# A change to a kernel

A Trainium2 kernel in raw Bass. Each change is traced through the code before it is run; then its result is given, and at the end why.

## The inputs

From the reference program:

~~~python
kernel_name = 'mk_adaln_d1_jaxref_r8_97f226'
~~~

The reference program's inputs, by name, type and shape:

~~~text
L0_attn_x: float32 [4, 1024, 128]
L0_attn_W_Q: float32 [128, 128]
L0_attn_W_KV: float32 [128, 256]
L0_attn_W1: float32 [128, 128]
L0_attn_b1: float32 [128]
L0_attn_W2: float32 [128, 128]
L0_attn_b2: float32 [128]
L0_ffn_w_router: float32 [8, 128]
L0_ffn_W1: float32 [8, 512, 128]
L0_ffn_b1: float32 [8, 512]
L0_ffn_W2: float32 [8, 128, 512]
L0_ffn_b2: float32 [8, 128]
L0_ffn_Ws1: float32 [512, 128]
L0_ffn_bs1: float32 [512]
L0_ffn_Ws2: float32 [128, 512]
L0_ffn_bs2: float32 [128]
L0_c: float32 [4, 128]
L0_wmod: float32 [128, 768]
~~~

## The kernel

This version passes the check below. Parts that the changes do not touch are left out, as marked.

~~~python
from contextlib import ExitStack
import concourse.bass as bass
from concourse import mybir
ACT = mybir.ActivationFunctionType
ALU = mybir.AluOpType
F32 = mybir.dt.float32
BF16 = mybir.dt.bfloat16
F32R = mybir.dt.float32r
I32 = mybir.dt.int32
AX_X = mybir.AxisListType.X
P = 128
B, S, D = 4, 1024, 128
STEPS = P // B
CH = S // STEPS
E, F = 8, 512
FT = F // P
GRP = 4
NG = CH // GRP
TOK = GRP * P
LR = 0.001
KAPPA = LR * 2.0 / (B * D)
# ... lines 22 to 28 stand in the diff
        ctx.enter_context(nc.allow_non_contiguous_dma(reason="small transposed operands"))
        def sb(name, shape, dt=F32):
            return ctx.enter_context(nc.sbuf_tensor(name, shape, dt))
        def sem(name):
            return ctx.enter_context(nc.semaphore(name))
        bank = [ctx.enter_context(nc.psum_tensor(f"bank{i}", [P, 512], F32)) for i in range(8)]
# ... lines 35 to 49 left out
        ident = sb("ident", [P, P])
        identb = sb("identb", [P, P], BF16)
        before = sb("before", [P, P])
        mk = sb("mk", [P, P])
        mkh = sb("mkh", [P, P])
        ones = sb("ones", [P, P])
        onesb = sb("onesb", [P, 1], BF16)
# ... lines 57 to 60 left out
        W1 = sb("W1", [P, D])
        W2 = sb("W2", [P, D])
# ... lines 63 to 79 left out
        class LayerNorm:
            def __init__(self, tag, shift):
# ... lines 82 to 86 left out
                self.tr = sem(f"{tag}_tr")
                self.copied = sem(f"{tag}_copied")
            def vector_stats(self, dve):
# ... lines 90 to 97 left out
                link(dve.tensor_tensor(tmp[:, :], me, mo, ALU.subtract))
# ... lines 99 to 104 left out
            def vector(self, dve):
# ... lines 106 to 116 left out
                with dve.Fori(0, NG // 2) as pair:
                    g = pair * 2
                    for k in range(2):
                        dve.wait_ge(self.tr, g + k + 1)
                        for j in range(GRP):
                            c = (g + k) * GRP + j
                            dve.tensor_scalar(hstage[:, k, j, :], xr[:, c, :], mean[:, bass.ts(c, 1)], rstd[:, bass.ts(c, 1)],
                                              ALU.subtract, ALU.mult).then_inc(self.norm, 1)
            def transpose(self, pe, g, k):
                pe.wait_ge(self.norm, (g + k + 1) * GRP)
                pe.wait_ge(self.copied, g + k + 1)
                for j in range(GRP):
                    t = pe.transpose(bank[k][:, j * P:(j + 1) * P], hstage[:, k, j, :], ident[:, :])
                t.then_inc(self.tr, 1)
            def scalar(self, act):
# ... lines 132 to 136 left out
                with act.Fori(0, NG // 2) as pair:
                    g = pair * 2
                    for k in range(2):
                        act.wait_ge(self.tr, g + k + 3)
# ... lines 141 to 147 left out
        with ExitStack() as stack, block() as blk:
# ... lines 149 to 160 left out
            def _(sp):
# ... lines 162 to 166 left out
                for e in range(E + 1):
                    w1s, w2s = (e_w1[e], e_w2[e]) if e < E else (s_w1, s_w2)
                    if e >= N_W:
                        sp.wait_ge(wt_ready, 2 * (e - N_W + 1))
                    sp.dma_start(w1n[:, e % N_W, :, :], w1s.rearrange("(n p) d -> p n d", p=P)).then_inc(s_w[e % N_W], 16)
                    sp.dma_start(w2n[:, e % N_W, :], w2s).then_inc(s_w[e % N_W], 16)
                sp.dma_start(wrT[:, :], w_router.rearrange("e d -> d e")).then_inc(s_b, 16)
                for e in range(E + 1):
                    src = e_b1[e] if e < E else s_b1
                    sp.dma_start(eb1[:, e, :], src.rearrange("(n p) -> p n", p=P)).then_inc(s_b, 16)
                sp.dma_start(bs2T[:, :], s_b2.rearrange("(d o) -> d o", o=1)).then_inc(s_b, 16)
                sp.dma_start(b2T[:, :], e_b2.rearrange("e d -> d e")).then_inc(s_b, 16)
                sp.wait_ge(s_b, 16 * (E + 4))
            @blk.gpsimd
            def _(pool):
                nc.gpsimd.memset(ones[:, :], 1.0)
                nc.gpsimd.memset(onesb[:, :], 1.0)
                nc.gpsimd.memset(hT[:, CH:CH + 2, :], 0.0)
            @blk.scalar
            def _(act):
                for dst, src in ((condT[:, :], cond.rearrange("b d -> d b")), (wmod[:, :], w_mod),
                                 (ident[:, :], ident_in), (before[:, :], before_in),
                                 (wq[:, :], w_q), (wkv[:, :], w_kv), (W1[:, :], w1), (W2[:, :], w2),
# ... lines 190 to 195 left out
                nc.scalar.copy(scB[:, :, :], scT[:, :].unsqueeze(2).broadcast_to([P, B, STEPS])).then_inc(sc_ready, 1)
                ln1.scalar(act)
                for e in range(E + 1):
                    for m, hi in enumerate((w1H, w2H)):
                        act.wait_ge(wt_ready, 2 * e + m + 1)
                        nc.scalar.copy(hi[:, e, :, :].rearrange("p n d -> p (n d)"),
                                       bank[WB[2 * (e % 2) + m]][:, :]).then_inc(w_hi, 1)
            @blk.tensor
            def _(pe):
# ... lines 205 to 211 left out
                pe.transpose(bank[2][:, 2 * P:3 * P], W2[:, :], ident[:, :])
                pe.transpose(bank[2][:, 3 * P:4 * P], wq[:, :], ident[:, :]).then_inc(mod_ready, 1)
                pe.sem_inc(ln1.tr, 2)
# ... lines 215 to 217 left out
                for e in range(E + 1):
                    pe.wait_ge(s_w[e % N_W], 32 * (e // N_W + 1))
                    for m in range(2):
                        if e >= 2:
                            pe.wait_ge(wt_copied, 2 * e - 3 + m)
                        for n in range(FT):
                            src = w2n[:, e % N_W, n * P:(n + 1) * P] if m else w1n[:, e % N_W, n, :]
                            t = pe.transpose(bank[WB[2 * (e % 2) + m]][:, n * P:(n + 1) * P], src, ident[:, :])
                        t.then_inc(wt_ready, 1)
            @blk.vector
            def _(dve):
# ... lines 229 to 242 left out
                dve.tensor_copy(identb[:, :], ident[:, :])
                dve.tensor_reduce(selc[:, :], ident[0:3 * E, 0:3 * E].rearrange("k (m e) -> k e m", m=3),
# ... lines 245 to 247 left out
                dve.tensor_scalar(mk[:, :], before[:, :], -KAPPA, None, ALU.mult)
# ... lines 249 to 265 left out
                for e in range(E + 1):
                    for m, (hi, lo) in enumerate(((w1H, w1L), (w2H, w2L))):
                        dve.wait_ge(w_hi, 2 * e + m + 1)
                        dve.tensor_tensor(lo[:, e, :, :].rearrange("p n d -> p (n d)"), bank[WB[2 * (e % 2) + m]][:, :],
                                          hi[:, e, :, :].rearrange("p n d -> p (n d)").bitcast(F32), ALU.subtract).then_inc(wt_copied, 1)
        scan_stack = ExitStack()
        psb = phase(scan_stack)
        RING = 4
        kv = [psb(f"kv{i}", [P, 2 * P]) for i in range(RING)]
# ... lines 275 to 288 stand in the diff
        chd = psb("chd", [P, 4, P])
# ... lines 290 to 302 stand in the diff
            q_kv, q_kvc, q_kg, q_krow, q_G, q_cast = (sem(f"q_{n}") for n in "kv kvc kg krow G cast".split())
            chk_done, chk_step = sem("chk_done"), sem("chk_step")
            @blk.tensor
            def _(pe):
                def mm(dst, lhs, rhs, start, stop):
                    return pe.matmul(dst, lhs, rhs, start=start, stop=stop, skip_group_check=True)
                def q_proj(q):
                    mm(LD[:, 0:P], wkv[:, 0:D], hT[:, q, :], True, True)
                    mm(LD[:, P:2 * P], wkv[:, D:2 * D], hT[:, q, :], True, True).then_inc(q_kv, 1)
                def q_gram(r):
                    pe.transpose(LD[:, 2 * P:3 * P], kv[r][:, 0:P], ident[:, :])
                    mm(LD[:, 3 * P:4 * P], kv[r][:, 0:P], kv[r][:, 0:P], True, True).then_inc(q_kg, 1)
                def l_upd1(m, r):
                    pe.wait_ge(l_g, 2 * m)
# ... lines 317 to 327 stand in the diff
                    if not first:
                        pe.wait_ge(l_erow, 4 * m)
                    mm(LA[:, 0:P], W1L[:, :], kTb[r][:, :], True, True).then_inc(l_z, 1)
                def l_z1(m, r):
                    pe.wait_ge(l_erow, 4 * m + 2)
                    mm(LA[:, 0:P], W1L[:, :], kTb[r][:, :], True, False)
                    pe.wait_ge(l_g, 2 * m + 1)
                    mm(LA[:, 0:P], gL[0][:, :], Gb[r][:, :], False, True).then_inc(l_z, 1)
                def l_gram_(m, j):
                    pe.wait_ge(l_a, 2 * m + j + 1)
                    if j == 0:
                        pe.wait_ge(l_W2, 3 * m + 3)
                    else:
# ... lines 341 to 354 stand in the diff
                    pe.transpose(LBb[:, 0:P], aL[:, :], identb[:, :])
                    pe.transpose(LBb[:, P:2 * P], tL[:, :], identb[:, :]).then_inc(l_T, 1)
                def l_etr_a(m, j):
                    pe.wait_ge(l_ea, 2 * m + j + 1)
                    pe.transpose(LAb[:, 0:P], eL[:, :], identb[:, :]).then_inc(l_etr, 1)
# ... lines 360 to 370 stand in the diff
                        pe.wait_ge(q_kvc, m + 2)
                    mm(LD[:, 0:P], eL[:, :], W2TL[:, :], j == 0, True).then_inc(l_f, 1)
                def l_etr_b():
                    pe.transpose(LAb[:, 0:P], eL[:, :], identb[:, :]).then_inc(l_etr, 1)
# ... lines 375 to 429 stand in the diff
                    mm(HF[:, 0:P], krow[r][:, :], gH[0][:, :], True, True)
                    mm(HF[:, P:P + 1], gH[0][:, :], ones[:, 0:1], True, True).then_inc(h_U1, 1)
# ... lines 432 to 439 stand in the diff
                q_gram(0)
                pe.wait_ge(q_G, 1)
                q_proj(1)
                pe.wait_ge(q_kvc, 2)
                q_gram(1)
                l_z0(0, 0, first=True)
                l_gram_(0, 0)
                l_y0(0, first=True)
                l_rows(0, 0)
                l_etr_a(0, 0)
# ... lines 450 to 454 left out
                l_z1(0, 0)
                l_gram_(0, 1)
                l_y1(0)
                l_rows(0, 1)
                l_etr_a(0, 1)
                l_fc(0)
                l_y_again(0, 1)
                l_fb(0, 1)
                l_etr_b()
                l_ee()
                with pe.Fori(0, CH // RING) as ring:
                    for r in range(RING):
# ... lines 467 to 525 stand in the diff
                    act.wait_ge(q_kv, q + 1)
                    nc.scalar.copy(kv[r][:, :], LD[:, 0:2 * P]).then_inc(q_kvc, 1)
                def q_rows(q, r):
                    act.wait_ge(q_kg, q + 1)
                    nc.scalar.copy(krow[r][:, :], LD[:, 2 * P:3 * P]).then_inc(q_krow, 1)
                def l_at(m, j):
                    if j == 0:
                        act.wait_ge(l_b1, 2 * m + 2)
# ... lines 534 to 549 stand in the diff
                    act.wait_ge(h_z, N_H * c + i + 1)
# ... lines 551 to 558 stand in the diff
                    act.wait_ge(h_etr, N_H * c + i + 1)
                    nc.scalar.copy(erowH[i % 2][:, :], HG[:, 0:P]).then_inc(h_erow, 1)
                nc.scalar.preload_act_table_set("silu_and_others")
                q_copy(0, 0)
                q_rows(0, 0)
# ... lines 564 to 576 stand in the diff
                        m, t = c + 1, (r + 2) % RING
                        h_at(c, 0)
# ... lines 579 to 599 stand in the diff
                    return dve.scalar_tensor_tensor(out=dst, in0=a, scalar=s, in1=b, op0=o0, op1=o1)
                def q_G_(q, r):
                    dve.wait_ge(q_krow, q + 1)
                    stt(G[r][:, :], LD[:, 3 * P:4 * P], 1.0, mkh[:, :], ALU.add, ALU.mult).then_inc(q_G, 1)
                def l_new1(m):
# ... lines 605 to 607 left out
                    stt(W1L[:, :], LD[:, 0:P], -KAPPA / 2, W1[:, :], ALU.mult, ALU.add).then_inc(l_W1, 1)
                    stt(b1L[:, :], LD[:, P:P + 1], -KAPPA / 2, b1c[:, :], ALU.mult, ALU.add).then_inc(l_b1, 1)
                    stt(b1hL[:, :], LD[:, P:P + 1], -KAPPA / 4, b1h[:, :], ALU.mult, ALU.add).then_inc(l_b1, 1)
                def l_new2(m):
                    dve.wait_ge(l_U2, m)
                    dve.wait_ge(h_W2, 3 * m)
                    stt(W2L[:, :], LB[:, 0:P], -KAPPA, W2[:, :], ALU.mult, ALU.add).then_inc(l_W2, 1)
                    stt(W2TL[:, :], LB[:, P:2 * P], -KAPPA, W2T[:, :], ALU.mult, ALU.add).then_inc(l_W2, 1)
# ... lines 616 to 622 stand in the diff
                    dve.wait_ge(l_ya, 2 * m + j + 1)
                    stt(eL[:, :], LC[:, 0:P], b2L[:, 0:1], kv[r][:, P:2 * P], ALU.add, ALU.subtract).then_inc(l_ea, 1)
                def l_e2(m, r, j):
                    dve.wait_ge(l_yb, 2 * m + j + 1)
# ... lines 627 to 658 stand in the diff
                    dve.wait_ge(h_sp, N_H * c + i + 1)
                    dve.wait_ge(h_f, N_H * c + i + 1)
                    dve.tensor_tensor(gH[i % 2][:, :], HF[:, 0:P], spH[:, :], ALU.mult).then_inc(h_g, 1)
                def h_new1(c):
                    dve.wait_ge(h_U1, c + 1)
                    for w, u, s, done in ((W1[:, :], HF[:, 0:P], -KAPPA / 2, h_W1), (b1c[:, :], HF[:, P:P + 1], -KAPPA / 2, h_b1),
                                          (b1h[:, :], HF[:, P:P + 1], -KAPPA / 4, h_b1)):
                        stt(w, u, s, w, ALU.mult, ALU.add).then_inc(done, 1)
                def h_new2(c):
                    dve.wait_ge(h_U2, c + 1)
                    for w, u in ((W2[:, :], HG[:, 0:P]), (W2T[:, :], HG[:, P:2 * P]), (b2c[:, :], HG[:, 2 * P:2 * P + 1])):
                        stt(w, u, -KAPPA, w, ALU.mult, ALU.add).then_inc(h_W2, 1)
                dve.tensor_copy(W1L[:, :], W1[:, :]).then_inc(l_W1, 1)
                for dst, src in ((b1L, b1c), (b1hL, b1h)):
                    dve.tensor_copy(dst[:, :], src[:, :]).then_inc(l_b1, 1)
                for dst, src in ((W2L, W2), (W2TL, W2T), (b2L, b2c)):
                    dve.tensor_copy(dst[:, :], src[:, :]).then_inc(l_W2, 1)
                dve.sem_inc(h_W1, 1)
                dve.sem_inc(h_b1, 2)
                dve.sem_inc(h_W2, 3)
                q_G_(0, 0)
                q_G_(1, 1)
                for j in range(2):
                    l_Ga(0, j)
                    l_e1(0, 0, j)
                    l_u_(0, j)
                    l_sp_(0, j)
                    l_e2(0, 0, j)
                    l_g_(0, j)
                    l_Ge(0, j)
                with dve.Fori(0, CH // RING) as ring:
                    for r in range(RING):
                        c = ring * RING + r
# ... lines 692 to 731 stand in the diff
                    pool.wait_ge(q_G, q + 1)
# ... lines 733 to 743 stand in the diff
                    pool.tensor_tensor(chd[:, 0, :], gH[0][:, :], gH[1][:, :], ALU.subtract).then_inc(chk_step, 1)
                    pool.tensor_tensor(chd[:, 1, :], gH[0][:, :], gH[0][:, :], ALU.mult).then_inc(chk_step, 1)
                    pool.wait_ge(h_erow, N_H * c + N_H)
                    pool.tensor_tensor(chd[:, 2, :], erowH[0][:, :], erowH[1][:, :], ALU.subtract).then_inc(chk_step, 1)
                    pool.tensor_tensor(chd[:, 3, :], erowH[0][:, :], erowH[0][:, :], ALU.mult).then_inc(chk_done, 1)
# ... lines 749 to 753 left out
                    flat = chk[:, :, :].rearrange("p a b -> p (a b)")
                    pool.tensor_tensor(flat, flat, chd[:, :, :].rearrange("p a b -> p (a b)"), ALU.add).then_inc(chk_step, 1)
                nc.gpsimd.memset(chk[:, :, :], 0.0).then_inc(chk_step, 1)
                pool.wait_ge(chk_step, 1)
# ... lines 758 to 769 stand in the diff
        count = psb("count", [1, 1], I32)
        with block() as blk:
            sums_ready, holds_step, total_ready, count_ready = sem("sums_ready"), sem("holds_step"), sem("total_ready"), sem("count_ready")
            @blk.vector
            def _(dve):
                dve.tensor_reduce(sums[:, :], chk[:, :, :], AX_X, ALU.add).then_inc(sums_ready, 1)
                dve.wait_ge(sums_ready, 1)
                for n in range(2):
                    dve.scalar_tensor_tensor(out=holds[:, 2 * n:2 * n + 1], in0=sums[:, 2 * n + 1:2 * n + 2], scalar=TOL * TOL,
# ... lines 779 to 786 left out
            def _(pe):
                pe.wait_ge(holds_step, 4)
                pe.matmul(bank[0][0:1, 0:4], ones[:, 0:1], holds[:, :], start=True, stop=True).then_inc(total_ready, 1)
# ... lines 790 to 793 left out
        with block() as blk:
            s_again, w2t_again, w2t_copied = sem("s_again"), sem("w2t_again"), sem("w2t_copied")
            k_step, kc_step, z_step, a_step, t_step = (sem(f"{n}_step") for n in ("k", "kc", "z", "a", "t"))
            y_step, e_step, u_step, sp_step, f_step = (sem(f"{n}_step") for n in ("y", "e", "u", "sp", "f"))
# ... lines 798 to 806 left out
            def _(sp):
                with sp.If(holding(sp) < 4 * P):
                    for dst, src in ((W1[:, :], w1), (W2[:, :], w2), (b1c[:, :], b1.rearrange("(d o) -> d o", o=1)),
                                     (b2c[:, :], b2.rearrange("(d o) -> d o", o=1))):
                        sp.dma_start(dst, src).then_inc(s_again, 16)
            @blk.tensor
            def _(pe):
                with pe.If(holding(pe) < 4 * P):
                    pe.wait_ge(s_again, 64)
                    pe.transpose(bank[0][:, 0:P], W2[:, :], ident[:, :]).then_inc(w2t_again, 1)
                    def step(c, j, n):
# ... lines 818 to 822 left out
                        pe.matmul(bank[1][:, 0:B], W1[:, :], k4[:, 0:B], start=True, stop=True).then_inc(z_step, 1)
                        pe.wait_ge(a_step, n + 1)
                        pe.matmul(bank[2][:, 0:B], W2[:, :], a4[:, :], start=True, stop=True).then_inc(y_step, 1)
# ... lines 826 to 828 left out
                        for m, src in enumerate((k4[:, 0:B], a4[:, :], e4[:, :], g4[:, :])):
                            t = pe.transpose(bank[4][0:B, m * P:(m + 1) * P], src, ident[:, :])
# ... lines 831 to 838 left out
            def _(act):
                with act.If(holding(act) < 4 * P):
                    def step(c, j, n):
                        act.wait_ge(k_step, n + 1)
                        nc.scalar.copy(k4[:, :], bank[0][:, 0:2 * B]).then_inc(kc_step, 1)
# ... lines 844 to 849 left out
            def _(dve):
                with dve.If(holding(dve) < 4 * P):
# ... lines 852 to 856 left out
                    def step(c, j, n):
                        dve.wait_ge(y_step, n + 1)
                        dve.scalar_tensor_tensor(out=e4[:, :], in0=bank[2][:, 0:B], scalar=b2c[:, 0:1], in1=k4[:, B:2 * B],
                                                 op0=ALU.add, op1=ALU.subtract).then_inc(e_step, 1)
# ... lines 861 to 864 left out
                        dve.scalar_tensor_tensor(out=sp4[:, :], in0=a4[:, :], scalar=1.0, in1=u4[:, :],
                                                 op0=ALU.add, op1=ALU.subtract).then_inc(sp_step, 1)
# ... lines 867 to 884 left out
        with ExitStack() as stack, block() as blk:
# ... lines 886 to 896 left out
            def _(pe):
                pe.matmul(bank[7][:, 0:D], wqT[:, :], W1[:, :], start=True, stop=True).then_inc(wz_ready, 1)
                pe.wait_ge(d_ready, 1)
                pe.matmul(bank[6][:, 0:D], ones[:, :], diag[:, :], start=True, stop=True).then_inc(b_ready, 1)
# ... lines 901 to 923 left out
            def _(act):
                act.wait_ge(wz_ready, 1)
                nc.scalar.copy(wz[:, :], bank[7][:, 0:D]).then_inc(wz_copied, 1)
# ... lines 927 to 936 left out
            def _(dve):
                dve.tensor_scalar(diag[:, :], ident[:, :], b2c[:, 0:1], None, ALU.mult).then_inc(d_ready, 1)
# ... lines 939 to 961 left out
        with ExitStack() as stack, block() as blk:
# ... lines 963 to 971 left out
            def _(pe):
# ... lines 973 to 978 left out
                pe.sem_inc(ln2.tr, 2)
# ... lines 980 to 985 left out
            def _(act):
                ln2.scalar(act)
                act.wait_ge(lg_ready, 1)
                nc.scalar.copy(logits[:, :, :].rearrange("p c e -> p (c e)"), bank[2][:, 0:CH * E]).then_inc(lg_copied, 1)
# ... lines 990 to 1024 left out
        with ExitStack() as stack, block() as blk:
# ... lines 1026 to 1043 left out
            HB, YB, GB, TB = (0, 1, 2, 3), (4, 5), 6, 7
# ... lines 1045 to 1062 left out
            def _(pe):
# ... lines 1064 to 1084 left out
                def gates_turn(g):
                    pe.wait_ge(gst_ready, g + 1)
                    for j in range(GRP):
                        tr = pe.transpose(bankb[TB][0:3 * E, j * P:(j + 1) * P], gst[:, j, :], identb[:, :])
                    tr.then_inc(gt_ready, 1)
                def result_turn(g, k):
                    pe.wait_ge(acc_ready, E * (g + 1) + ACC0)
                    for j in range(GRP):
                        tr = pe.transpose(bank[TB][:, j * P:(j + 1) * P], acc[k][:, j * P:(j + 1) * P], ident[:, :])
                    tr.then_inc(f_ready, 1)
# ... lines 1095 to 1113 left out
            def _(act):
# ... lines 1115 to 1121 left out
                def gates_turned(g, k):
                    act.wait_ge(gt_ready, g + 1)
                    nc.scalar.copy(gT[k][:, :], bankb[TB][0:3 * E, 0:TOK]).then_inc(gT_ready, 1)
# ... lines 1125 to 1130 left out
                def step(p, i, first, last):
# ... lines 1132 to 1134 left out
                    if e:
                        act.wait_ge(gb_ready, r + 1)
                        act.wait_ge(p_ready, t - 1 + P0)
                        nc.scalar.copy(gbs[(e - 1) % 2][:, :], bank[GB][:, :]).then_inc(gbs_ready, 1)
# ... lines 1139 to 1142 left out
            def _(dve):
                def prepare(g, k):
# ... lines 1145 to 1150 left out
                    dve.tensor_tensor(hgL[k][:, :], hg, hgH[k][:, :].bitcast(F32), ALU.subtract).then_inc(hg_ready, 1)
                def split(p, i):
                    _, _, _, t, _ = where(p + i // N_IT, i % N_IT)
                    dve.wait_ge(y_ready, t - 1 + Y0)
                    for n in range(FT):
                        dve.wait_ge(x_ready, FT * t + n + 1 + X0)
                        dve.tensor_copy(hhH[i % 2][:, n, :], hx[n % 2][:, :]).then_inc(hi_ready, 1)
                        dve.wait_ge(hi_ready, FT * t + n + 1)
                        dve.tensor_tensor(hhL[i % 2][:, n, :], hx[n % 2][:, :], hhH[i % 2][:, n, :].bitcast(F32),
                                          ALU.subtract).then_inc(h_ready, 1)
# ... lines 1161 to 1235 left out
~~~

## The check

Each version is built for the chip and then run in the instruction-level simulator with its race detector on. The run must end, and the outputs must be finite and agree with the reference within bounds. A version can fail by a data race, a semaphore race, a deadlock, NaN or inf, wrong values, a read of memory that it has not written, or a refusal by the build. The simulator fills memory that was never written with NaN and refuses most reads of bytes that still belong to an earlier tile.

## Change 1, to the kernel above

~~~diff
--- before.py
+++ after.py
@@ -22,7 +22,7 @@
 SCALE = (1 + 2 / E) ** -0.5
 EPS = 1e-5
 N_H = 3
-TOL = 2.0 ** -11
+TOL = 2.0 ** -10
 def program(nc, x, w_q, w_kv, w1, b1, w2, b2, w_router, e_w1, e_b1, e_w2, e_b2,
             s_w1, s_b1, s_w2, s_b2, cond, w_mod, ident_in, before_in, out):
     with ExitStack() as ctx:
@@ -275,14 +275,12 @@
         krow = [psb(f"krow{i}", [P, P]) for i in range(RING)]
         G = [psb(f"G{i}", [P, P]) for i in range(RING)]
         kTb, krowb, Gb = ([psb(f"{n}{i}", [P, P], BF16) for i in range(RING)] for n in ("kTb", "krowb", "Gb"))
-        aH, tH, eH, GaH, GeH, arowH, uH, spH = (psb(n, [P, P]) for n in ("aH", "tH", "eH", "GaH", "GeH", "arowH", "uH", "spH"))
-        erowH, gH = ([psb(f"{n}{i}", [P, P]) for i in range(2)] for n in ("erowH", "gH"))
-        aL, tL, eL, GaL, GeL, arowL, erowLb, arowLb = (
-            psb(n, [P, P], BF16) for n in ("aL", "tL", "eL", "GaL", "GeL", "arowL", "erowLb", "arowLb"))
+        aH, tH, eH, GaH, GeH, uH, spH = (psb(n, [P, P]) for n in ("aH", "tH", "eH", "GaH", "GeH", "uH", "spH"))
+        arowH, erowH, gH = ([psb(f"{n}{i}", [P, P]) for i in range(2)] for n in ("arowH", "erowH", "gH"))
+        aL, tL, eL = (psb(n, [P, P], BF16) for n in ("aL", "tL", "eL"))
         uL, spL = psb("uL", [P, P]), psb("spL", [P, P])
-        erowL = [psb(f"erowL{i}", [P, P], BF16) for i in range(2)]
-        gL = [psb(f"gL{i}", [P, P], BF16) for i in range(2)]
-        arowX, erowX, GeX = (psb(n, [P, P]) for n in ("arowX", "erowX", "GeX"))
+        GaL, GeL, arowL, gL = ([psb(f"{n}{i}", [P, P], BF16) for i in range(2)] for n in ("GaL", "GeL", "arowL", "gL"))
+        erowL = [psb(f"erowL{i}", [P, P], BF16) for i in range(3)]
         W1L, W2L, W2TL = (psb(n, [P, P], BF16) for n in ("W1L", "W2L", "W2TL"))
         b1L, b1hL, b2L = (psb(n, [P, 1]) for n in ("b1L", "b1hL", "b2L"))
         chk = psb("chk", [P, 4, P])
@@ -290,13 +288,13 @@
         HZ, HY, HF, HG, LA, LB, LC, LD = (bank[i] for i in range(8))
         LAb, LBb = bankb[4], bankb[5]
         with block() as blk:
-            h_z, h_a, h_t, h_gram, h_GaM, h_y, h_e, h_tr, h_arow, h_u, h_sp, h_f, h_g, h_etr, h_erow = (
-                sem(f"h_{n}") for n in "z a t gram GaM y e tr arow u sp f g etr erow".split())
-            h_gE, h_GeM = sem("h_gE"), sem("h_GeM")
+            h_z, h_a, h_t, h_y, h_e, h_Ta, h_Tt, h_arow, h_u, h_sp, h_f, h_g, h_etr, h_erow = (
+                sem(f"h_{n}") for n in "z a t y e Ta Tt arow u sp f g etr erow".split())
+            h_gram, h_GaM, h_GeM = sem("h_gram"), sem("h_GaM"), sem("h_GeM")
             h_U1, h_W1, h_U2 = sem("h_U1"), sem("h_W1"), sem("h_U2")
             h_b1, h_W2 = sem("h_b1"), sem("h_W2")
-            l_z, l_a, l_t, l_gram, l_GaM, l_ya, l_ea, l_T, l_arow, l_u, l_sp, l_yb, l_eb, l_f, l_g, l_gE, l_GeM, l_cast = (
-                sem(f"l_{n}") for n in "z a t gram GaM ya ea T arow u sp yb eb f g gE GeM cast".split())
+            l_z, l_a, l_t, l_gram, l_GaM, l_ya, l_ea, l_T, l_arow, l_u, l_sp, l_yb, l_eb, l_f, l_g, l_gE, l_GeM = (
+                sem(f"l_{n}") for n in "z a t gram GaM ya ea T arow u sp yb eb f g gE GeM".split())
             l_etr, l_erow = sem("l_etr"), sem("l_erow")
             l_U1, l_W1, l_U2 = sem("l_U1"), sem("l_W1"), sem("l_U2")
             l_b1, l_W2 = sem("l_b1"), sem("l_W2")
@@ -317,11 +315,12 @@
                     mm(LD[:, 0:P], krowb[(r - 1) % RING][:, :], gL[1][:, :], True, True)
                     mm(LD[:, P:P + 1], gL[1][:, :], onesb[:, :], True, True).then_inc(l_U1, 1)
                 def l_upd2(m):
-                    pe.wait_ge(l_cast, 2 * m)
+                    pe.wait_ge(l_arow, 2 * m)
+                    pe.wait_ge(l_erow, 4 * m)
                     pe.wait_ge(l_u, 2 * m)
-                    mm(LB[:, 0:P], arowLb[:, :], erowLb[:, :], True, True)
-                    mm(LB[:, P:2 * P], erowLb[:, :], arowLb[:, :], True, True)
-                    mm(LB[:, 2 * P:2 * P + 1], erowLb[:, :], onesb[:, :], True, True).then_inc(l_U2, 1)
+                    mm(LB[:, 0:P], arowL[1][:, :], erowL[2][:, :], True, True)
+                    mm(LB[:, P:2 * P], erowL[2][:, :], arowL[1][:, :], True, True)
+                    mm(LB[:, 2 * P:2 * P + 1], erowL[2][:, :], onesb[:, :], True, True).then_inc(l_U2, 1)
                 def l_z0(m, r, first=False):
                     pe.wait_ge(l_W1, m + 1)
                     pe.wait_ge(q_cast, m + 1)
@@ -341,14 +340,17 @@
                         pe.wait_ge(l_u, 2 * m + 1)
                     mm(LB[:, 0:P], aL[:, :], aL[:, :], True, True).then_inc(l_gram, 1)
                 def l_y0(m, first=False):
+                    pe.wait_ge(l_a, 2 * m + 1)
+                    pe.wait_ge(l_W2, 3 * m + 3)
                     if not first:
                         pe.wait_ge(l_GeM, 2 * m)
                     mm(LC[:, 0:P], W2L[:, :], aL[:, :], True, True).then_inc(l_ya, 1)
                 def l_y1(m):
+                    pe.wait_ge(l_a, 2 * m + 2)
                     pe.wait_ge(l_GeM, 2 * m + 1)
                     mm(LC[:, 0:P], W2L[:, :], aL[:, :], True, False)
                     pe.wait_ge(l_GaM, 2 * m + 2)
-                    mm(LC[:, 0:P], erowL[1][:, :], GaL[:, :], False, True).then_inc(l_ya, 1)
+                    mm(LC[:, 0:P], erowL[1][:, :], GaL[1][:, :], False, True).then_inc(l_ya, 1)
                 def l_rows(m, j):
                     pe.wait_ge(l_t, 2 * m + j + 1)
                     pe.wait_ge(l_GaM, 2 * m + j + 1)
@@ -360,11 +362,11 @@
                 def l_y_again(m, j):
                     mm(LC[:, 0:P], W2L[:, :], aL[:, :], True, False)
                     pe.wait_ge(l_erow, 4 * m + 2 * j + 1)
-                    mm(LC[:, 0:P], erowL[0][:, :], GaL[:, :], False, True).then_inc(l_yb, 1)
+                    mm(LC[:, 0:P], erowL[0][:, :], GaL[j][:, :], False, True).then_inc(l_yb, 1)
                 def l_fc(m):
                     pe.wait_ge(q_G, m + 2)
                     pe.wait_ge(l_arow, 2 * m + 1)
-                    mm(LD[:, 0:P], GeL[:, :], arowL[:, :], True, False)
+                    mm(LD[:, 0:P], GeL[0][:, :], arowL[0][:, :], True, False)
                 def l_fb(m, j):
                     pe.wait_ge(l_eb, 2 * m + j + 1)
                     if j == 0:
@@ -375,55 +377,63 @@
                 def l_ee():
                     mm(LC[:, 0:P], eL[:, :], eL[:, :], True, True).then_inc(l_gE, 1)
                 def h_z0(c, r):
+                    pe.wait_ge(q_cast, c + 1)
+                    pe.wait_ge(l_g, 2 * c + 2)
+                    mm(HZ[:, 0:P], gL[1][:, :], Gb[r][:, :], True, False)
                     pe.wait_ge(h_W1, c + 1)
-                    pe.wait_ge(q_cast, c + 1)
-                    mm(HZ[:, 0:P], W1[:, :], kv[r][:, 0:P], True, False)
-                    pe.wait_ge(l_g, 2 * c + 2)
-                    mm(HZ[:, 0:P], gL[1][:, :], Gb[r][:, :], False, True).then_inc(h_z, 1)
+                    mm(HZ[:, 0:P], W1[:, :], kv[r][:, 0:P], False, True).then_inc(h_z, 1)
                 def h_zb(c, r, i):
-                    pe.wait_ge(h_t, N_H * c + i)
+                    pe.wait_ge(h_u, N_H * c + i)
                     mm(HZ[:, 0:P], W1[:, :], kv[r][:, 0:P], True, False)
                 def h_zg(c, r, i):
                     pe.wait_ge(h_g, N_H * c + i)
                     mm(HZ[:, 0:P], gH[(i - 1) % 2][:, :], G[r][:, :], False, True).then_inc(h_z, 1)
+                def h_yc(c, i):
+                    if i == 0:
+                        pe.wait_ge(l_GaM, 2 * c + 2)
+                        pe.wait_ge(l_erow, 4 * c + 4)
+                        mm(HY[:, 0:P], erowL[2][:, :], GaL[1][:, :], True, False)
+                    else:
+                        pe.wait_ge(h_GaM, (N_H - 1) * c + i)
+                        pe.wait_ge(h_GeM, (N_H - 1) * c + i)
+                        pe.wait_ge(h_erow, N_H * c + i)
+                        mm(HY[:, 0:P], erowH[(i - 1) % 2][:, :], GaH[:, :], True, False)
+                def h_yb(c, i):
+                    pe.wait_ge(h_a, N_H * c + i + 1)
+                    if i == 0:
+                        pe.wait_ge(h_W2, 3 * c + 3)
+                    mm(HY[:, 0:P], W2[:, :], aH[:, :], False, True).then_inc(h_y, 1)
+                def h_Ta_(c, i):
+                    pe.wait_ge(h_a, N_H * c + i + 1)
+                    if i == 0:
+                        pe.wait_ge(h_W2, 3 * c + 3)
+                    else:
+                        pe.wait_ge(h_erow, N_H * c + i)
+                    pe.transpose(HG[:, 0:P], aH[:, :], ident[:, :]).then_inc(h_Ta, 1)
+                def h_Tt_(c, i):
+                    pe.wait_ge(h_t, N_H * c + i + 1)
+                    pe.transpose(HZ[:, P:2 * P], tH[:, :], ident[:, :]).then_inc(h_Tt, 1)
                 def h_fc(c, i):
                     if i == 0:
                         pe.wait_ge(h_b1, 2 * c + 2)
                         pe.wait_ge(l_GeM, 2 * c + 2)
                         pe.wait_ge(l_arow, 2 * c + 2)
-                        mm(HF[:, 0:P], GeX[:, :], arowX[:, :], True, False)
+                        mm(HF[:, 0:P], GeL[1][:, :], arowL[1][:, :], True, False)
                     else:
                         pe.wait_ge(h_g, N_H * c + i)
                         pe.wait_ge(h_GeM, (N_H - 1) * c + i)
                         pe.wait_ge(h_arow, N_H * c + i)
-                        mm(HF[:, 0:P], GeH[:, :], arowH[:, :], True, False)
-                def h_gram_(c, i):
-                    pe.wait_ge(h_a, N_H * c + i + 1)
-                    if i == 0:
-                        pe.wait_ge(h_W2, 3 * c + 3)
-                    else:
-                        pe.wait_ge(h_erow, N_H * c + i)
-                    mm(HG[:, 0:P], aH[:, :], aH[:, :], True, True).then_inc(h_gram, 1)
-                def h_yb(c, i):
-                    if i:
-                        pe.wait_ge(h_GeM, (N_H - 1) * c + i)
-                    mm(HY[:, 0:P], W2[:, :], aH[:, :], True, False)
-                def h_yc(c, i):
-                    pe.wait_ge(h_GaM, N_H * c + i + 1)
-                    if i == 0:
-                        pe.wait_ge(l_erow, 4 * c + 4)
-                    mm(HY[:, 0:P], (erowH[(i - 1) % 2] if i else erowX)[:, :], GaH[:, :], False, True).then_inc(h_y, 1)
-                def h_rows(c, i):
-                    pe.wait_ge(h_t, N_H * c + i + 1)
-                    pe.transpose(HG[:, 0:P], aH[:, :], ident[:, :])
-                    pe.transpose(HG[:, P:2 * P], tH[:, :], ident[:, :]).then_inc(h_tr, 1)
+                        mm(HF[:, 0:P], GeH[:, :], arowH[(i - 1) % 2][:, :], True, False)
                 def h_fb(c, i):
                     pe.wait_ge(h_e, N_H * c + i + 1)
                     mm(HF[:, 0:P], eH[:, :], W2T[:, :], False, True).then_inc(h_f, 1)
-                def h_ee():
-                    mm(HY[:, 0:P], eH[:, :], eH[:, :], True, True).then_inc(h_gE, 1)
+                def h_grams(c, i):
+                    pe.wait_ge(h_e, N_H * c + i + 1)
+                    mm(HY[:, 0:P], aH[:, :], aH[:, :], True, True)
+                    mm(HY[:, P:2 * P], eH[:, :], eH[:, :], True, True).then_inc(h_gram, 1)
                 def h_etr_(c, i):
-                    pe.wait_ge(h_u, N_H * c + i + 1)
+                    pe.wait_ge(h_e, N_H * c + i + 1)
+                    pe.wait_ge(h_arow, N_H * c + i + 1)
                     pe.transpose(HG[:, 0:P], eH[:, :], ident[:, :]).then_inc(h_etr, 1)
                 def h_upd1(c, r):
                     pe.wait_ge(h_g, N_H * c + N_H)
@@ -432,8 +442,8 @@
                 def h_upd2(c):
                     pe.wait_ge(h_arow, N_H * c + N_H)
                     pe.wait_ge(h_erow, N_H * c + N_H)
-                    mm(HG[:, 0:P], arowH[:, :], erowH[0][:, :], True, True)
-                    mm(HG[:, P:2 * P], erowH[0][:, :], arowH[:, :], True, True)
+                    mm(HG[:, 0:P], arowH[0][:, :], erowH[0][:, :], True, True)
+                    mm(HG[:, P:2 * P], erowH[0][:, :], arowH[0][:, :], True, True)
                     mm(HG[:, 2 * P:2 * P + 1], erowH[0][:, :], ones[:, 0:1], True, True).then_inc(h_U2, 1)
                 q_proj(0)
                 pe.wait_ge(q_kvc, 1)
@@ -467,59 +477,59 @@
                         c = ring * RING + r
                         m, s = c + 1, (r + 1) % RING
                         l_upd1(m, s)
+                        l_upd2(m)
                         h_z0(c, r)
                         h_fc(c, 0)
-                        l_upd2(m)
+                        h_yc(c, 0)
                         l_z0(m, s)
                         pe.wait_ge(l_b1, 2 * m + 2)
                         q_proj(c + 2)
-                        h_gram_(c, 0)
                         h_yb(c, 0)
+                        h_Tt_(c, 0)
+                        l_y0(m)
+                        h_Ta_(c, 0)
+                        l_gram_(m, 0)
+                        h_fb(c, 0)
+                        l_etr_a(m, 0)
+                        h_etr_(c, 0)
+                        l_rows(m, 0)
+                        h_grams(c, 0)
                         h_zb(c, r, 1)
-                        l_gram_(m, 0)
-                        l_y0(m)
-                        h_yc(c, 0)
-                        h_rows(c, 0)
-                        l_rows(m, 0)
-                        l_etr_a(m, 0)
-                        h_fb(c, 0)
-                        h_ee()
                         l_y_again(m, 0)
-                        h_etr_(c, 0)
                         h_zg(c, r, 1)
-                        h_fc(c, 1)
                         l_fb(m, 0)
                         l_etr_b()
+                        h_fc(c, 1)
+                        h_Ta_(c, 1)
+                        h_yc(c, 1)
+                        h_yb(c, 1)
+                        h_Tt_(c, 1)
+                        q_gram((r + 2) % RING)
+                        l_z1(m, s)
                         l_ee()
-                        h_gram_(c, 1)
-                        h_yb(c, 1)
+                        h_etr_(c, 1)
+                        h_fb(c, 1)
+                        h_grams(c, 1)
+                        l_gram_(m, 1)
                         h_zb(c, r, 2)
-                        l_z1(m, s)
-                        h_yc(c, 1)
-                        h_rows(c, 1)
-                        q_gram((r + 2) % RING)
-                        l_gram_(m, 1)
-                        h_fb(c, 1)
-                        h_ee()
-                        h_etr_(c, 1)
+                        h_zg(c, r, 2)
+                        l_fc(m)
                         l_y1(m)
-                        l_rows(m, 1)
-                        h_zg(c, r, 2)
+                        h_yc(c, 2)
+                        h_Ta_(c, 2)
                         h_fc(c, 2)
                         l_etr_a(m, 1)
-                        l_fc(m)
-                        h_gram_(c, 2)
                         h_yb(c, 2)
+                        h_Tt_(c, 2)
+                        l_rows(m, 1)
                         l_y_again(m, 1)
-                        h_yc(c, 2)
-                        h_rows(c, 2)
+                        h_etr_(c, 2)
+                        h_fb(c, 2)
                         l_fb(m, 1)
                         l_etr_b()
                         l_ee()
-                        h_fb(c, 2)
-                        h_etr_(c, 2)
+                        h_upd2(c)
                         h_upd1(c, r)
-                        h_upd2(c)
             @blk.scalar
             def _(act):
                 def q_copy(q, r):
@@ -534,16 +544,12 @@
                     act.wait_ge(l_z, 2 * m + j + 1)
                     nc.scalar.activation(aL[:, :], LA[:, 0:P], ACT.Silu, bias=b1L[:, 0:1]).then_inc(l_a, 1)
                     nc.scalar.activation(tL[:, :], LA[:, 0:P], ACT.Tanh, bias=b1hL[:, 0:1], scale=0.5).then_inc(l_t, 1)
-                def l_arow_(m, j, first=False):
-                    if j == 1 and not first:
-                        act.wait_ge(l_cast, 2 * m)
+                def l_arow_(m, j):
                     act.wait_ge(l_T, 2 * m + j + 1)
-                    nc.scalar.copy((arowX if j else arowL)[:, :], LBb[:, 0:P]).then_inc(l_arow, 1)
-                def l_erow_(m, n, first=False):
-                    if n == 3 and not first:
-                        act.wait_ge(l_cast, 2 * m)
+                    nc.scalar.copy(arowL[j][:, :], LBb[:, 0:P]).then_inc(l_arow, 1)
+                def l_erow_(m, n):
                     act.wait_ge(l_etr, 4 * m + n + 1)
-                    nc.scalar.copy((erowX if n == 3 else erowL[n % 2])[:, :], LAb[:, 0:P]).then_inc(l_erow, 1)
+                    nc.scalar.copy(erowL[2 if n == 3 else n % 2][:, :], LAb[:, 0:P]).then_inc(l_erow, 1)
                 def h_at(c, i):
                     if i == 0:
                         act.wait_ge(h_b1, 2 * c + 2)
@@ -551,8 +557,8 @@
                     nc.scalar.activation(aH[:, :], HZ[:, 0:P], ACT.Silu, bias=b1c[:, 0:1]).then_inc(h_a, 1)
                     nc.scalar.activation(tH[:, :], HZ[:, 0:P], ACT.Tanh, bias=b1h[:, 0:1], scale=0.5).then_inc(h_t, 1)
                 def h_arow_(c, i):
-                    act.wait_ge(h_tr, N_H * c + i + 1)
-                    nc.scalar.copy(arowH[:, :], HG[:, 0:P]).then_inc(h_arow, 1)
+                    act.wait_ge(h_Ta, N_H * c + i + 1)
+                    nc.scalar.copy(arowH[i % 2][:, :], HG[:, 0:P]).then_inc(h_arow, 1)
                 def h_erow_(c, i):
                     if i == 0:
                         act.wait_ge(chk_done, c + 1)
@@ -564,13 +570,13 @@
                 q_copy(1, 1)
                 q_rows(1, 1)
                 l_at(0, 0)
-                l_arow_(0, 0, first=True)
-                l_erow_(0, 0, first=True)
-                l_erow_(0, 1, first=True)
+                l_arow_(0, 0)
+                l_erow_(0, 0)
+                l_erow_(0, 1)
                 l_at(0, 1)
-                l_arow_(0, 1, first=True)
-                l_erow_(0, 2, first=True)
-                l_erow_(0, 3, first=True)
+                l_arow_(0, 1)
+                l_erow_(0, 2)
+                l_erow_(0, 3)
                 with act.Fori(0, CH // RING) as ring:
                     for r in range(RING):
                         c = ring * RING + r
@@ -579,21 +585,21 @@
                         l_at(m, 0)
                         q_copy(c + 2, t)
                         h_arow_(c, 0)
-                        l_arow_(m, 0)
                         l_erow_(m, 0)
                         h_erow_(c, 0)
+                        l_arow_(m, 0)
                         h_at(c, 1)
                         l_erow_(m, 1)
-                        l_at(m, 1)
                         h_arow_(c, 1)
                         q_rows(c + 2, t)
+                        l_at(m, 1)
                         h_erow_(c, 1)
+                        h_at(c, 2)
+                        h_arow_(c, 2)
+                        l_erow_(m, 2)
                         l_arow_(m, 1)
-                        h_at(c, 2)
-                        l_erow_(m, 2)
-                        h_arow_(c, 2)
+                        h_erow_(c, 2)
                         l_erow_(m, 3)
-                        h_erow_(c, 2)
             @blk.vector
             def _(dve):
                 def stt(dst, a, s, b, o0, o1):
@@ -616,7 +622,7 @@
                     stt(b2L[:, :], LB[:, 2 * P:2 * P + 1], -KAPPA, b2c[:, :], ALU.mult, ALU.add).then_inc(l_W2, 1)
                 def l_Ga(m, j):
                     dve.wait_ge(l_gram, 2 * m + j + 1)
-                    stt(GaL[:, :], LB[:, 0:P], 1.0, mk[:, :], ALU.add, ALU.mult).then_inc(l_GaM, 1)
+                    stt(GaL[j][:, :], LB[:, 0:P], 1.0, mk[:, :], ALU.add, ALU.mult).then_inc(l_GaM, 1)
                 def l_e1(m, r, j):
                     if j == 0:
                         dve.wait_ge(l_W2, 3 * m + 3)
@@ -627,32 +633,33 @@
                     stt(eL[:, :], LC[:, 0:P], b2L[:, 0:1], kv[r][:, P:2 * P], ALU.add, ALU.subtract).then_inc(l_eb, 1)
                 def l_u_(m, j):
                     dve.wait_ge(l_arow, 2 * m + j + 1)
-                    stt(uL[:, :], (arowX if j else arowL)[:, :], -1.0, LBb[:, P:2 * P], ALU.add, ALU.mult).then_inc(l_u, 1)
+                    stt(uL[:, :], arowL[j][:, :], -1.0, LBb[:, P:2 * P], ALU.add, ALU.mult).then_inc(l_u, 1)
                 def l_sp_(m, j):
                     dve.wait_ge(l_u, 2 * m + j + 1)
-                    stt(spL[:, :], (arowX if j else arowL)[:, :], 1.0, uL[:, :], ALU.add, ALU.subtract).then_inc(l_sp, 1)
+                    stt(spL[:, :], arowL[j][:, :], 1.0, uL[:, :], ALU.add, ALU.subtract).then_inc(l_sp, 1)
                 def l_g_(m, j):
                     dve.wait_ge(l_sp, 2 * m + j + 1)
                     dve.wait_ge(l_f, 2 * m + j + 1)
                     dve.tensor_tensor(gL[j][:, :], LD[:, 0:P], spL[:, :], ALU.mult).then_inc(l_g, 1)
                 def l_Ge(m, j):
                     dve.wait_ge(l_gE, 2 * m + j + 1)
-                    dve.tensor_tensor((GeX if j else GeL)[:, :], LC[:, 0:P], mk[:, :], ALU.mult).then_inc(l_GeM, 1)
+                    dve.tensor_tensor(GeL[j][:, :], LC[:, 0:P], mk[:, :], ALU.mult).then_inc(l_GeM, 1)
                 def h_Ga(c, i):
-                    dve.wait_ge(h_gram, N_H * c + i + 1)
-                    stt(GaH[:, :], HG[:, 0:P], 1.0, mk[:, :], ALU.add, ALU.mult).then_inc(h_GaM, 1)
+                    dve.wait_ge(h_gram, (N_H - 1) * c + i + 1)
+                    stt(GaH[:, :], HY[:, 0:P], 1.0, mk[:, :], ALU.add, ALU.mult).then_inc(h_GaM, 1)
                 def h_e_(c, r, i):
                     dve.wait_ge(h_y, N_H * c + i + 1)
                     stt(eH[:, :], HY[:, 0:P], b2c[:, 0:1], kv[r][:, P:2 * P], ALU.add, ALU.subtract).then_inc(h_e, 1)
                 def h_u_(c, i):
                     dve.wait_ge(h_arow, N_H * c + i + 1)
-                    stt(uH[:, :], arowH[:, :], -1.0, HG[:, P:2 * P], ALU.add, ALU.mult).then_inc(h_u, 1)
+                    dve.wait_ge(h_Tt, N_H * c + i + 1)
+                    stt(uH[:, :], arowH[i % 2][:, :], -1.0, HZ[:, P:2 * P], ALU.add, ALU.mult).then_inc(h_u, 1)
                 def h_sp_(c, i):
                     dve.wait_ge(h_u, N_H * c + i + 1)
-                    stt(spH[:, :], arowH[:, :], 1.0, uH[:, :], ALU.add, ALU.subtract).then_inc(h_sp, 1)
+                    stt(spH[:, :], arowH[i % 2][:, :], 1.0, uH[:, :], ALU.add, ALU.subtract).then_inc(h_sp, 1)
                 def h_Ge(c, i):
-                    dve.wait_ge(h_gE, (N_H - 1) * c + i + 1)
-                    dve.tensor_tensor(GeH[:, :], HY[:, 0:P], mk[:, :], ALU.mult).then_inc(h_GeM, 1)
+                    dve.wait_ge(h_gram, (N_H - 1) * c + i + 1)
+                    dve.tensor_tensor(GeH[:, :], HY[:, P:2 * P], mk[:, :], ALU.mult).then_inc(h_GeM, 1)
                 def h_g_(c, i):
                     if i == 0:
                         dve.wait_ge(chk_done, c + 1)
@@ -692,40 +699,39 @@
                         m, s = c + 1, (r + 1) % RING
                         l_new1(m)
                         l_new2(m)
+                        h_e_(c, r, 0)
+                        l_e1(m, s, 0)
+                        l_Ga(m, 0)
+                        h_u_(c, 0)
+                        h_sp_(c, 0)
+                        h_g_(c, 0)
                         h_Ga(c, 0)
-                        l_Ga(m, 0)
-                        l_e1(m, s, 0)
-                        h_e_(c, r, 0)
-                        h_u_(c, 0)
+                        l_e2(m, s, 0)
+                        h_Ge(c, 0)
                         l_u_(m, 0)
-                        h_sp_(c, 0)
-                        h_Ge(c, 0)
-                        h_g_(c, 0)
-                        l_e2(m, s, 0)
                         l_sp_(m, 0)
                         l_g_(m, 0)
+                        h_u_(c, 1)
+                        h_e_(c, r, 1)
+                        h_sp_(c, 1)
                         l_Ge(m, 0)
+                        q_G_(c + 2, (r + 2) % RING)
+                        h_g_(c, 1)
                         h_Ga(c, 1)
-                        h_e_(c, r, 1)
-                        h_u_(c, 1)
                         l_Ga(m, 1)
-                        h_sp_(c, 1)
                         h_Ge(c, 1)
-                        h_g_(c, 1)
                         l_e1(m, s, 1)
-                        q_G_(c + 2, (r + 2) % RING)
+                        h_u_(c, 2)
+                        h_e_(c, r, 2)
+                        h_sp_(c, 2)
+                        l_e2(m, s, 1)
                         l_u_(m, 1)
                         l_sp_(m, 1)
-                        h_Ga(c, 2)
-                        l_e2(m, s, 1)
-                        h_e_(c, r, 2)
+                        h_g_(c, 2)
                         l_g_(m, 1)
                         l_Ge(m, 1)
-                        h_u_(c, 2)
-                        h_sp_(c, 2)
-                        h_g_(c, 2)
+                        h_new2(c)
                         h_new1(c)
-                        h_new2(c)
             @blk.gpsimd
             def _(pool):
                 def q_cast_(q, r):
@@ -733,11 +739,6 @@
                     pool.tensor_tensor(kTb[r][:, :], kv[r][:, 0:P], ones[:, :], ALU.mult)
                     pool.tensor_tensor(Gb[r][:, :], G[r][:, :], ones[:, :], ALU.mult)
                     pool.tensor_tensor(krowb[r][:, :], krow[r][:, :], ones[:, :], ALU.mult).then_inc(q_cast, 1)
-                def l_cast_(m):
-                    pool.wait_ge(l_arow, 2 * m + 2)
-                    pool.tensor_tensor(arowLb[:, :], arowX[:, :], ones[:, :], ALU.mult).then_inc(l_cast, 1)
-                    pool.wait_ge(l_erow, 4 * m + 4)
-                    pool.tensor_tensor(erowLb[:, :], erowX[:, :], ones[:, :], ALU.mult).then_inc(l_cast, 1)
                 def check(c):
                     pool.wait_ge(chk_step, c * 6 + 1)
                     pool.wait_ge(h_g, N_H * c + N_H)
@@ -758,12 +759,10 @@
                 pool.sem_inc(chk_done, 1)
                 q_cast_(0, 0)
                 q_cast_(1, 1)
-                l_cast_(0)
                 with pool.Fori(0, CH // RING) as ring:
                     for r in range(RING):
                         c = ring * RING + r
                         q_cast_(c + 2, (r + 2) % RING)
-                        l_cast_(c + 1)
                         check(c)
         sums = psb("sums", [P, 4])
         holds = psb("holds", [P, 4])
~~~

### Trace

Step 1. Hunks in order.
- TOL goes from 2^-11 to 2^-10.
- Buffers: arowH, GaL, GeL, arowL and gL become pairs, erowL a triple in bf16. arowX, erowX, GeX, arowLb and erowLb go.
- Semaphores: h_tr becomes h_Ta and h_Tt; h_gE and l_cast go.
- PE `l_` functions: l_upd2 reads arowL[1], erowL[2]; l_y0 and l_y1 gain l_a waits; l_fc, l_y_again and l_y1 index the pairs.
- PE `h_` functions: h_z0 swaps its two matmuls; h_zb waits h_u; h_yc opens HY and h_yb closes it; tH turns into HZ[:, P:2P]; h_grams puts two grams into HY.
- The PE loop order changes, with l_etr_a and q_gram moved among others.
- The ACT copies and order change, as do the DVE reads (GaH from HY, uH from HZ) and order.
- Pool loses l_cast_.

Step 2. New buffers. h_fc(c,0), h_yc(c,0) and l_upd2(c+1) read index-1 GeL, arowL and GaL, and erowL[2]. At c=0 the prologue writes them: l_arow_(0,1) gives l_arow=2, l_erow_(0,3) gives l_erow=4, l_Ga(0,1) gives l_GaM=2, l_Ge(0,1) gives l_GeM=2. The waits are 2, 4, 2 and 2. They are next rewritten behind l_T 2m+2, l_etr 4m+4, l_gram 2m+2 and l_gE 2m+2, all raised by PE instructions after these readers, and matmuls complete in program order. Nothing is unwritten or overwritten early.

Step 3. Legality and accumulation. h_fc(c,0) and h_yc(c,0) are bf16 pairs whose groups an fp32 pair closes, as h_z0 already mixed. HY is opened by h_yc and closed by h_yb with no other HY write between. HF is the same from h_fc to h_fb. In HZ, h_zb(1) to h_zg(1) has no h_Tt between, and h_zb(2), h_zg(2) are adjacent. The has_written bits of each open group survive.

Step 4. HZ and HG hazards. Does h_Tt(c,i) collide with ACT on HZ? It waits h_t 3c+i+1, after both activations. Does h_zb(c,1) overwrite tH's transpose? It waits h_u 3c+1, after DVE's read. h_z0(c) writes HZ before its h_W1 wait, but the preceding h_upd1(c-1) waited h_g 3c, whose chain runs through h_sp and h_u. HG alternates h_Ta, h_arow, h_etr, h_erow, each with a wait.

Step 5. HY hazards. h_grams waits h_e, so DVE's read is over. h_yc(c,1) waits h_GaM 2c+1 and h_GeM 2c+1, so both gram reads are over. h_gram rises twice per chunk, which matches (N_H-1)*c+i+1; a middle trip c=3 waits 7 and 8 with exactly those available.

Step 6. Does moving l_etr_a leave LA protected? The old loop had `l_rows(m, 0)` before `l_etr_a(m, 0)`, and l_rows holds `pe.wait_ge(l_t, 2 * m + j + 1)`. The new order is l_gram_(m,0), h_fb(c,0), `l_etr_a(m, 0)`, h_etr_(c,0), `l_rows(m, 0)`. l_etr_a waits only l_ea 2m+1, then transposes into LAb[:, 0:P], bank 4. ACT's l_at issues Silu from LA (l_a), then `nc.scalar.activation(tL[:, :], LA[:, 0:P], ACT.Tanh, ...)` (l_t), reading the same bank.

Step 7. Is there another path from that Tanh to the transpose? At c=0, m=1, l_ea=3 needs l_ya 3, which l_y0(1) raises after l_a 3, Silu alone. l_e1 also waits l_W2 6, a DVE count. Other PE waits before the transpose are l_z0's, l_b1 4, h_a 1, h_t 1, h_W2 3, l_GeM 2, l_GaM 2 and h_e 1. h_a 1 and h_t 1 come from h_at(0,0), issued on ACT before l_at(1,0). The first ACT results after the Tanh are q_kvc 3 and h_arow 1; PE waits for them only in l_fb(1,0) and h_etr_(0,0), both later. DVE's l_e1 precedes h_u_(0,0), so h_arow does not enter through DVE. The Tanh read and the PE write of LA are unordered, on every chunk.

Step 8. The j=1 place: l_etr_a(m,1) also precedes l_rows(m,1). Here h_yc(c,2) waited h_erow 3c+2, produced by ACT after l_at(m,1) on a strict FIFO queue, so it is covered by the printed order.

Step 9. Does q_gram keep its protection on LD? Formerly l_z1 preceded it, carrying `pe.wait_ge(l_g, 2 * m + 1)`. Now q_gram comes before l_z1, directly after h_Tt_(c,1), and has no wait of its own. It writes LD[:, 2P:4P]. DVE's l_g_(m,0) reads LD[:, 0:P] of the same bank 7 after l_f 2m+1, which l_fb(m,0) raised. PE waits between are h_g 3c+1, h_GeM 2c+1, h_arow, h_erow, h_a 3c+2, h_GaM and h_t 3c+2. On DVE, h_g_(c,0), h_Ga(c,0) and h_Ge(c,0) all precede l_g_(m,0), so none of their counts proves it finished. h_a and h_t come from h_at(c,1), fed by h_zg(c,1), before l_fb. The columns differ, but the Trainium skill's PSUM page says that a TensorE write and a VectorE access in one bank and quadrant collide even at disjoint columns. This is a second unordered pair.

Step 10. Deadlock. DVE at h_Ga(c,0) needs h_grams, behind l_rows (l_GaM, earlier on DVE) and h_etr_ (h_arow; ACT needs only h_Ta). l_e2(m,0) needs l_y_again, behind h_u and l_erow 4m+1, available. h_u_(c,1) needs h_Ta(c,1), behind l_fb(m,0), fed by l_e2. l_Ge(m,0) needs l_ee after l_z1, fed by l_g. h_g_(c,1) needs h_fb(c,1), fed by h_e_. l_Ga(m,1), l_e1(m,1), l_e2(m,1) and l_g_(m,1) each find their PE producers behind satisfied counts; the last trip has the same shape. No cycle appears.

Step 11. Values. The hidden gram now lags one iterate, with kappa about 3.9e-6; the convergence check with its exact fallback remains. The looser TOL alone gives no clear wrong value.

Step 12. Weighing. Two accesses lost the waits they inherited from instructions formerly in front: the LA transpose against the Tanh read (same bytes), and q_gram against l_g's read of bank LD. The LA pair is met first, in the first chunk. Actual timing would often separate both pairs, so the numbers may be right, yet no semaphore orders them. The forecast is a data race on PSUM.

Verdict before the run: it fails with a data race (chance of passing: 8 in 100).

### Result

The version failed with a data race.

~~~text
PsumBankConflict: PSUM bank conflict (core 0): PE WRITE(bank4) and the earlier Activation READ(bank4) both use PSUM bank 4, partitions 0-31, and nothing orders them: the earlier instruction is Activation instruction #81 and engine PE is only synchronized with Activation instructions through #80.
Prior Instruction I-1639 : ACT Activation out=[dt.bfloat16@tL_set:[[128, 128], [1, 128]]] in=[dt.float32@bank4_set:[[512, 128], [1, 128]], dt.float32@b1hL_set:[[1, 128], [1, 1]], 0.5, 0] func=ActivationFunctionType.Tanh  update:S[l_t]++1
Current Instruction I-899 :  PE Matmult wait:S[l_ea]>=R[PE_tmp_880] out=[dt.bfloat16@bank4_set:[[1024, 128], [1, 128]]] in=[dt.bfloat16@identb_set:[[128, 128], [1, 128]], dt.bfloat16@eL_set:[[128, 128], [1, 128]]] start_tensor_calc=True stop_tensor_calc=True is_transpose=True tile_size=(128, 128) tile_position=(0, 0)  update:S[l_etr]++1
~~~

## Trying a fix

Steps 6 and 7 found it: PE `l_etr_a` (I-899), waiting only on `l_ea`, overwrites bank4 beside Activation #81, the Tanh raising `l_t`. The repair needs an explicit `l_t` wait there. Step 9's bank-7 slip gets an `l_g` wait before the loop's `q_gram`.

~~~diff
--- before.py
+++ after.py
@@ -358,4 +358,5 @@
                     pe.transpose(LBb[:, P:2 * P], tL[:, :], identb[:, :]).then_inc(l_T, 1)
                 def l_etr_a(m, j):
+                    pe.wait_ge(l_t, 2 * m + j + 1)
                     pe.wait_ge(l_ea, 2 * m + j + 1)
                     pe.transpose(LAb[:, 0:P], eL[:, :], identb[:, :]).then_inc(l_etr, 1)
@@ -505,4 +506,5 @@
                         h_yb(c, 1)
                         h_Tt_(c, 1)
+                        pe.wait_ge(l_g, 2 * m + 1)
                         q_gram((r + 2) % RING)
                         l_z1(m, s)
~~~

The count `2 * m + j + 1` of `l_t` covers the Tanh in both uses of `l_etr_a`; `l_g` at `2 * m + 1` covers DVE's read of LD. Neither wait should deadlock: the Tanh follows a Silu already waited for, and `l_z1` waits for the same `l_g` count directly after `q_gram`. The remaining risk is another inherited ordering lost in the new loop, or a deviation from the lagged gram; neither shows in the printed code. Chance of passing: 85 in 100.

The patched version passed the check.

The run confirms that both waits together leave no conflict the check sees, without deadlock; no run tested the `q_gram` wait alone, and the patched version was not run on a chip. The patch cures the fault and keeps the new order. It gives up overlapping the LA transpose with Tanh, and `q_gram` with DVE's `l_g_` read. For j=1, `h_erow` already supplies the order. By the printed code, putting `q_gram` behind `l_z1` would also serve; no run shows it.

## Why change 1 failed

In the first kernel `l_rows(m, 0)` stood before `l_etr_a(m, 0)`, and `l_z1(m, s)` before `q_gram`; their waits protected `l_etr_a` and `q_gram`, which had no wait of their own for these reads.

The rule, from the message and the PSUM page of the Trainium skill, is that no two of TensorE (PE), ScalarE and VectorE may use one bank and quadrant at once. On a chip this raises `PSUM_COLLISION`, and here the bytes overlap as well, so Tanh could read wrong data. No run shows whether the two overlap in time on a chip.

The trace in hindsight. Steps 6 and 7 decided it. Step 8 also holds: `h_erow_(c, 1)` follows `l_at(m, 1)` on ACT, and `h_yc(c, 2)` waits for 3c+2. One detail of step 1 is false: `gL` does not become a pair, because the first kernel already built it with `for i in range(2)`. The list of other PE waits in step 7 is incomplete: it omits, among others, l_arow 2, an ACT count raised before this Tanh. Step 7 is also wrong that PE waits for q_kvc 3 and h_arow 1 only in l_fb(1,0) and h_etr_(0,0): `h_fc(0, 1)` waits for h_arow 1 too, but it also stands after the transpose. None of these slips changes the forecast.

The second pair, in step 9, is not named by the message because the run stopped first. By the printed code it is unordered in the failing version, and the patched version orders it, but no run showed it by itself. The pass of the patched version agrees with steps 2, 3, 5 and 10 in the simulator.

To carry over. When PE instructions are reordered, list for each PSUM write whose place, or whose waits ahead of it, changed every other engine that still reads or writes its bank and quadrant, and for each of these engines find a wait now ahead of the write that counts the last of its accesses or something ordered after it. A count raised by the first of two activations (here l_a) does not cover the second.
